# A change to a kernel

A Trainium2 kernel in raw Bass. Each change is traced through the code before it is run; then its result is given, and at the end why.

## The inputs

From the reference program:

~~~python
kernel_name = 'mk_prb_d1_jaxref_r8_6d6c79'
~~~

The reference program's inputs, by name, type and shape:

~~~text
L0_attn_x: float32 [4, 1024, 128]
L0_attn_in_proj_w: float32 [256, 128]
L0_attn_in_proj_b: float32 [256]
L0_attn_conv_w: float32 [128, 1, 4]
L0_attn_conv_b: float32 [128]
L0_attn_x_proj_w: float32 [96, 128]
L0_attn_x_proj_b: float32 [96]
L0_attn_dt_proj_w: float32 [128, 64]
L0_attn_dt_proj_b: float32 [128]
L0_attn_A_log: float32 [1, 16]
L0_attn_D_param: float32 [128]
L0_attn_out_proj_w: float32 [128, 128]
L0_attn_out_proj_b: float32 [128]
L0_attn_skip_proj_w: float32 [128, 128]
L0_attn_skip_proj_b: float32 [128]
L0_ffn_rms_w: float32 [128]
L0_ffn_gate_w: float32 [8, 128]
L0_ffn_W1: float32 [8, 128, 512]
L0_ffn_b1: float32 [8, 512]
L0_ffn_W2: float32 [8, 512, 128]
L0_ffn_b2: float32 [8, 128]
~~~

## The kernel

This version passes the check below. Parts that the changes do not touch are left out, as marked.

~~~python
from contextlib import ExitStack
import concourse.bass as bass
from concourse import mybir
F32 = mybir.dt.float32
BF16 = mybir.dt.bfloat16
I32 = mybir.dt.int32
ALU = mybir.AluOpType
ACT = mybir.ActivationFunctionType
AX_X = mybir.AxisListType.X
P = 128
B, T, D = 4, 1024, 128
N = 16
K = 4
R = 64
E, F = 8, 512
L = 512
HALVES = T // L
CH = B * HALVES
BPC = L // P
NB = CH * BPC
EC = P // N
UNITS = D // EC
UB = UNITS * HALVES
QUADS = 4
FC = F // P
TILES = NB + E - 1
TPB = TILES // (B - 1)
assert TPB * (B - 1) == TILES
LN_EPS, RMS_EPS = 1e-5, 1e-6
SOFTPLUS_CUT = 30.0
# ... lines 31 to 42 stand in the diff
                  ident_in, strict_in, sel_in, red_in, first_in, tile_in, out):
    pool_units = [w for w in range(UB) if w not in DVE_P]
    pool_last = [w for w in range(UB) if w not in DVE_P_LAST]
    NP, ND = len(pool_units), len(DVE_P)
    with ExitStack() as ctx:
        def sb(name, shape, dt=F32):
            return ctx.enter_context(nc.sbuf_tensor(name, shape, dt))
        def sem(name):
            return ctx.enter_context(nc.semaphore(name))
        acc = sb("acc", [P, NB, D])
        dd = sb("dd", [P, CH, 2, L])
        xc = sb("xc", [P, CH, L])
        sres = sb("sres", [P, CH, L])
        hst = sb("hst", [P, UNITS, L])
        xr = hst[:, UNITS // 2:UNITS, :].rearrange("p u (j d) -> p (u j) d", d=D)
        dbu = sb("dbu", [P, RING_B, L])
        ch_ = sb("ch", [P, RING_P, L])
        brep = sb("brep", [P, HALVES, L])
        crep = sb("crep", [P, HALVES, L])
        parts = sb("parts", [P, 3, 2 * L], BF16)
        rest = sb("rest", [P, 2 * L])
        stack = sb("stack", [P, HALVES, 2, 4, L], BF16)
        y1 = sb("y1", [P, L])
        yg = sb("yg", [P, L])
        wst = sb("wst", [P, 2, 2 * F])
        bst = sb("bst", [3, 2, F + D], BF16)
        xs = sb("xs", [P, 2, D])
        xsT = sb("xsT", [P, P])
        th = sb("th", [P, F])
        hid = sb("hid", [P, F])
        ysb = sb("ysb", [P, 2, D])
# ... lines 74 to 81 left out
        ident = sb("ident", [P, P])
# ... lines 83 to 89 left out
        wout = sb("wout", [P, D])
        wskip = sb("wskip", [P, D])
        wgate = sb("wgate", [P, E])
        col = sb("col", [P, 10 + K])
        lowb, rms, cw = col[0:R, 8:9], col[:, 9:10], col[:, 10:10 + K]
        ob = sb("ob", [2, D])
        nega = sb("nega", [P, 2])
        onesb = sb("onesb", [3, P], BF16)
# ... lines 98 to 104 left out
        cnt = sb("cnt", [P, 6, E])
        cnti = sb("cnti", [P, E], I32)
        posi = sb("posi", [P, NB], I32)
        tilec = sb("tilec", [1, TILES, E])
        tcmp = sb("tcmp", [1, TILES, E])
        tef = sb("tef", [1, TILES])
        tei = sb("tei", [1, TILES], I32)
        score = sb("score", [P, NB])
        zero = th
        bank = [ctx.enter_context(nc.psum_tensor(f"bank{i}", [P, 512], F32)) for i in range(8)]
        bank_d, bank_u, bank_y, bank_h, bank_m, bank_f = bank[0:2], bank[2:4], bank[4], bank[5], bank[6], bank[7]
        rows_in = nc.dram_tensor("rows_in", [TILES * P, D], F32, kind="Internal").ap()
        rows_out = nc.dram_tensor("rows_out", [TILES * P, D], F32, kind="Internal").ap()
        bias_parts = nc.dram_tensor("bias_parts", [E, 3, F + D], BF16, kind="Internal").ap()
        part_rows = nc.dram_tensor("part_rows", [D, 3, 2, L], BF16, kind="Internal").ap()
        x_in = [sem(f"x_in{c}") for c in range(CH)]
        consts_in = sem("consts_in")
        gate_in = sem("gate_in")
# ... lines 123 to 129 stand in the diff
        stack_in = sem("stack_in")
        out_stored = sem("out_stored")
        const_made = sem("const_made")
        zero_made = sem("zero_made")
        sel_made = sem("sel_made")
# ... lines 135 to 174 left out
        mulb = sem("mulb")
        scanned = sem("scanned")
        pool_p = sem("pool_p")
        dve_p = sem("dve_p")
        reduced = sem("reduced")
        y1_made = sem("y1_made")
        yg_made = sem("yg_made")
        proj_made = sem("proj_made")
        acc_added = sem("acc_added")
# ... lines 184 to 190 left out
        crep_ready = sem("crep_ready")
        xs_turned = sem("xs_turned")
        xs_copied = sem("xs_copied")
        hidden = sem("hidden")
        tanh_made = sem("tanh_made")
        gated = sem("gated")
        down = sem("down")
        ys_copied = sem("ys_copied")
        combined = sem("combined")
        CONSTS = [(win, w_in), (wx, w_x), (wdt, w_dt), (wout, w_out), (wskip, w_skip), (col, cols),
                  (ob, out_b2), (strict, strict_in), (sel, None),
                  (red, red_in), (first, first_in), (tilec, tile_in)]
# ... lines 203 to 209 stand in the diff
                return dd[:, c, :, :].rearrange("p w t -> p (w t)")
            return dd[:, bass.ds(c, 1), :, :].rearrange("p a w t -> p (a w t)")
        def row_of(tile, c):
            if isinstance(c, int):
                return tile[:, c, :]
            return tile[:, bass.ds(c, 1), :].rearrange("p a t -> p (a t)")
        def blocks_of(c):
            if isinstance(c, int):
                return acc[:, BPC * c:BPC * c + BPC, :]
            return acc[:, bass.ds(c * BPC, BPC), :]
        block = ctx.enter_context(nc.Block())
        @block.sync
        def _(sp):
            for credited, n in CREDITS:
                sp.sem_inc(credited, n)
            for c in range(CH):
                sp.dma_start(acc[:, BPC * c:BPC * c + BPC, :], x_blocks[:, BPC * c:BPC * c + BPC, :]).then_inc(x_in[c], 16)
                if c == 1:
                    sp.dma_start(ident[:, :], ident_in).then_inc(gate_in, 16)
                    sp.dma_start(wgate[:, :], w_gate).then_inc(gate_in, 16)
                    sp.dma_start(bb[:, 0, :], b1b2).then_inc(gate_in, 16)
            for dst, src in CONSTS:
                if src is None:
                    sp.dma_start(rest[:, 0:P], sel_in).then_inc(consts_in, 16)
                    continue
                sp.dma_start(dst[tuple(slice(None) for _ in dst.shape)], src).then_inc(consts_in, 16)
            sp.wait_ge(zero_made, 1)
# ... lines 237 to 240 left out
            sp.dma_start(rows_in[2 * TILES // 3 * P:, :].rearrange("(n p) d -> p n d", p=P),
                         zero[:, 0:P].unsqueeze(1).broadcast_to([P, TILES // 3, P])).then_inc(rows_zeroed, 16)
            sp.wait_ge(bsplit, 6)
            sp.dma_start(bias_parts, bbp[:, :, :]).then_inc(bias_stored, 16)
            def load_stack(c, h):
                sp.wait_ge(lo_made, c + 1)
                if not (isinstance(c, int) and c == 0):
                    sp.wait_ge(repd, UNITS * (c - 1) + 1)
                    sp.wait_ge(repu, UNITS * (c - 1) + 1)
                sp.dma_start(part_rows.rearrange("d k w t -> d (k w t)"),
                             parts[:, :, :].rearrange("p k t -> p (k t)")).then_inc(parts_stored, 16)
                sp.wait_ge(parts_stored, 16 * (c + 1))
                for q in range(QUADS):
                    for w in range(2):
                        src = part_rows[32 * q:32 * q + 32].rearrange("(m e) k w t -> (e k) w m t", m=4)
                        sp.dma_start(stack[32 * q:32 * q + 3 * EC, h, w, :, :], src[:, w, :, :]).then_inc(stack_in, 16)
            load_stack(0, 0)
# ... lines 258 to 285 stand in the diff
        def _(pool):
            pool.memset(zero[:, :], 0.0).then_inc(zero_made, 1)
            pool.memset(ones[:, :], 1.0).then_inc(const_made, 1)
            pool.memset(onesb[:, :], 1.0).then_inc(const_made, 1)
            for c in range(CH):
                pool.wait_ge(small, 12)
                pool.wait_ge(xn_made, BPC * (c + 1))
                pool.tensor_tensor(xr[:, BPC * c:BPC * c + BPC, :], xn[c % 2],
                                   sm[:, 9, BPC * c:BPC * c + BPC].unsqueeze(2).broadcast_to([P, BPC, D]),
                                   ALU.mult).then_inc(xr_made, 1)
            pool.wait_ge(xr_made, CH)
            pool.wait_ge(rows_zeroed, 48)
            pool.wait_ge(routed, 1)
            for j in range(NB):
                pool.indirect_dma_start(out=rows_in[:, :], out_offset=bass.IndirectOffsetOnAxis(ap=posi[:, j:j + 1], axis=0),
                                        in_=xr[:, j, :], in_offset=None).then_inc(scattered, 16)
            def split_rest(c):
                pool.wait_ge(hi_made, c + 1)
                pool.tensor_tensor(rest[:, :], dd_of(c), parts[:, 0, :], ALU.subtract).then_inc(rest_made, 1)
            def split_lo(c):
                pool.wait_ge(mid_made, c + 1)
                pool.tensor_tensor(parts[:, 2, :], rest[:, :], parts[:, 1, :], ALU.subtract).then_inc(lo_made, 1)
# ... lines 308 to 341 stand in the diff
                act.wait_ge(small, n)
                act.activation(lg, src, ACT.Ln).then_inc(ln_made, 1)
                act.wait_ge(ln_made, 1 if n == 1 else 3)
                act.activation(guess, lg, ACT.Exp, scale=-0.5).then_inc(ln_made, 1)
# ... lines 346 to 348 left out
            act.activation(nega[:, 0:1], col[:, 5:6], ACT.Exp).then_inc(expa_made, 1)
            act.activation(sel[:, :], rest[:, 0:P], ACT.Copy).then_inc(sel_made, 1)
            for c in range(CH):
                act.wait_ge(xt_turned, c + 1)
                act.activation(dd[:, c, 1, :], bank[c % 2][:, :], ACT.Copy).then_inc(xt_copied, 1)
# ... lines 354 to 357 left out
                act.activation(xin[c % 2][:, K - 1:], bank[5][:, :], ACT.Identity, bias=col[:, 0:1]).then_inc(xin_copied, 1)
# ... lines 359 to 361 left out
                act.activation(conv[c % 2], xin[c % 2][:, K - 1:], ACT.Identity, bias=col[:, 2:3],
                               scale=cw[:, K - 1:K]).then_inc(tap_made, 1)
                act.wait_ge(inres_made, c + 1)
                act.activation(sres[:, c, :], bank[6][:, :], ACT.Silu, bias=col[:, 1:2]).then_inc(sres_made, 1)
                if c >= 1:
                    act.wait_ge(conv_step, 3 * c)
                    act.activation(xc[:, c - 1, :], conv[(c - 1) % 2], ACT.Silu).then_inc(xc_made, 1)
            act.wait_ge(conv_step, 3 * CH)
            act.activation(xc[:, CH - 1, :], conv[(CH - 1) % 2], ACT.Silu).then_inc(xc_made, 1)
# ... lines 371 to 387 left out
            def split_hi(c):
                act.wait_ge(du_made, CH)
                if not (isinstance(c, int) and c == 0):
                    act.wait_ge(parts_stored, 16 * c)
                act.activation(parts[:, 0, :], dd_of(c), ACT.Copy).then_inc(hi_made, 1)
            def split_mid(c):
                act.wait_ge(rest_made, c + 1)
                act.activation(parts[:, 1, :], rest[:, :], ACT.Copy).then_inc(mid_made, 1)
            def brep_copy(c, h):
                act.wait_ge(brep_mm, c + 1)
                if not (isinstance(c, int) and c == 0):
                    act.wait_ge(mulb, UNITS * (c - 1) + 1 + BANKS)
                act.activation(brep[:, h, :], bank_f[:, :], ACT.Identity, bias=col[:, 6:7]).then_inc(brep_ready, 1)
            def crep_copy(c, h):
                act.wait_ge(crep_mm, c + 1)
                if not (isinstance(c, int) and c == 0):
                    act.wait_ge(reduced, 4 * (c - 1) + GROUPS)
                act.activation(crep[:, h, :], bank_f[:, :], ACT.Identity, bias=col[:, 7:8]).then_inc(crep_ready, 1)
            def decay(b, w):
                act.wait_ge(repd, b * UB + w + 1)
                act.activation(bank_d[w % 2][:, :], bank_d[w % 2][:, :], ACT.Exp, scale=nega[:, 1:2]).then_inc(exped, 1)
            act.wait_ge(nega_made, 1)
            split_hi(0)
            brep_copy(0, 0)
            act.wait_ge(bias_stored, 16)
            crep_copy(0, 0)
# ... lines 414 to 455 stand in the diff
            def stat(ins):
                steps[0] += 1
                ins.then_inc(small, 1)
                dve.wait_ge(small, steps[0])
            dve.memset(xin[0][:, 0:K - 1], 0.0).then_inc(pad_made, 1)
            for j in range(NB):
                if j % BPC == 0:
                    dve.wait_ge(x_in[j // BPC], 16)
                dve.bn_stats(stats[:, j, :], acc[:, j, :]).then_inc(stat_made, 1)
            dve.wait_ge(stat_made, NB)
            for j in range(NB):
                dve.bn_aggr(mv[:, j, :], stats[:, j, :]).then_inc(aggregated, 1)
            dve.wait_ge(aggregated, NB)
            var = mv[:, :, 1]
            stat(dve.tensor_scalar(sm[:, 0, :], var, LN_EPS, None, ALU.add))
            def newton(value, guess, tmp, result):
                stat(dve.tensor_tensor(tmp, guess, guess, ALU.mult))
                stat(dve.tensor_tensor(tmp, tmp, value, ALU.mult))
# ... lines 474 to 480 left out
            def normalise(c):
# ... lines 482 to 484 left out
                for j in range(BPC):
                    n = BPC * c + j
                    dve.tensor_scalar(xn[c % 2][:, j, :], acc[:, n, :], mv[:, n, 0:1], sm[:, 4, n:n + 1],
                                      ALU.subtract, ALU.mult).then_inc(xn_made, 1)
# ... lines 489 to 494 left out
            dve.tensor_scalar(wgate[:, :], wgate[:, :], rms, None, ALU.mult).then_inc(gatew_made, 1)
# ... lines 496 to 507 left out
            dve.tensor_scalar(nega[:, 1:2], nega[:, 0:1], -1.0, None, ALU.mult).then_inc(nega_made, 1)
            def convolve(c):
# ... lines 510 to 514 left out
                for n, k in enumerate(range(K - 2, -1, -1)):
                    if n:
                        dve.wait_ge(conv_step, 3 * c + n)
                    dve.scalar_tensor_tensor(out=conv[c % 2], in0=xin[c % 2][:, k:k + L], scalar=cw[:, k:k + 1],
                                             in1=conv[c % 2], op0=ALU.mult, op1=ALU.add).then_inc(conv_step, 1)
# ... lines 520 to 567 left out
            dve.tensor_scalar(tei[:, :], tef[:, :], float(E - 1), None, ALU.min).then_inc(routed, 1)
            def cut(c):
# ... lines 570 to 572 left out
                dve.tensor_scalar(soft_z[c % 2], bank[c % 2][:, :], col[:, 3:4], SOFTPLUS_CUT, ALU.add, ALU.min).then_inc(z_made, 1)
            cut(0)
            for c in range(CH):
# ... lines 576 to 578 left out
                dve.scalar_tensor_tensor(out=dd[:, c, 0, :], in0=bank[c % 2][:, :], scalar=col[:, 3:4], in1=soft_l[c % 2],
                                         op0=ALU.add, op1=ALU.max).then_inc(delta_made, 1)
                if c >= 1:
                    dve.wait_ge(delta_made, c)
                    dve.tensor_tensor(dd[:, c - 1, 1, :], dd[:, c - 1, 0, :], xc[:, c - 1, :], ALU.mult).then_inc(du_made, 1)
            dve.wait_ge(delta_made, CH)
            dve.tensor_tensor(dd[:, CH - 1, 1, :], dd[:, CH - 1, 0, :], xc[:, CH - 1, :], ALU.mult).then_inc(du_made, 1)
            def drive(b, w):
                h, u = divmod(w, UNITS)
                dve.wait_ge(repu, b * UB + w + 1)
                dve.wait_ge(brep_ready, b * HALVES + h + 1)
                dve.tensor_tensor(dbu[:, w % RING_B, :], bank_u[w % 2][:, :], brep[:, h, :], ALU.mult).then_inc(mulb, 1)
            def scan(b, w, last):
                h, u = divmod(w, UNITS)
                dve.wait_ge(exped, b * UB + w + 1)
                dve.wait_ge(mulb, b * UB + w + 1 + BANKS)
                v, units_p, units_d = (w - UNITS, pool_last, DVE_P_LAST) if last and w >= UNITS else (w - UNITS, pool_units, DVE_P)
                back = 0 if v >= 0 else 1
                v %= UB
                if v in units_d:
                    dve.wait_ge(dve_p, (b - back) * ND + before(units_d, v) + 1 + ND)
                else:
                    dve.wait_ge(pool_p, (b - back) * NP + before(units_p, v) + 1 + NP)
                if w == UNITS // 2:
                    dve.wait_ge(scattered, 16 * NB)
                start = hst[:, u, L - 1:L] if h else 0.0
                dve.tensor_tensor_scan(hst[:, u, :], bank_d[w % 2][:, :], dbu[:, w % RING_B, :], start,
                                       ALU.mult, ALU.add).then_inc(scanned, 1)
            drive(0, 0)
            drive(0, 1)
            def combine(j):
# ... lines 610 to 655 stand in the diff
                pe.wait_ge(xn_made, BPC * (c + 1))
                if c >= 2:
                    pe.wait_ge(xt_copied, c - 1)
                for j in range(BPC):
                    mm = pe.transpose(bank[c % 2][:, P * j:P * j + P], xn[c % 2][:, j, :], ident[:, :])
                mm.then_inc(xt_turned, 1)
            pe.wait_ge(gate_in, 48)
            turn(0)
            for c in range(CH):
                if c + 1 < CH:
# ... lines 666 to 674 left out
                pe.matmul(bank[5][:, :], win[:, 0:D], xt, start=True, stop=True).then_inc(inx_made, 1)
                if c >= 1:
                    pe.wait_ge(sres_made, c)
                pe.matmul(bank[6][:, :], win[:, D:2 * D], xt, start=True, stop=True).then_inc(inres_made, 1)
                if c >= 2:
                    pe.wait_ge(skip_added, c - 1)
                for j in range(BPC):
                    o = bank[2 + c % 2][:, P * j:P * j + P]
                    pe.matmul(o, ones[0:2, :], ob[:, :], start=True, stop=False)
                    mm = pe.matmul(o, xt[:, P * j:P * j + P], wskip[:, :], start=False, stop=True)
                mm.then_inc(skip_made, 1)
                for j in range(BPC):
                    n = BPC * c + j
                    mm = pe.matmul(bank[4][:, E * n:E * n + E], xt[:, P * j:P * j + P], wgate[:, :], start=True, stop=True)
                mm.then_inc(gate_made, 1)
            pe.wait_ge(route, 9)
            pe.wait_ge(skip_added, CH)
# ... lines 692 to 694 left out
            def low_rank(c):
# ... lines 696 to 698 left out
                pe.matmul(bank[7][0:R, :], wx[:, 0:R], xc[:, c, :], start=True, stop=True).then_inc(low_made, 1)
# ... lines 700 to 707 left out
            def brep_matmul(c):
                if isinstance(c, int) and c == 0:
                    pe.wait_ge(low_copied, CH)
                else:
                    pe.wait_ge(acc_added, c - 1 + 1)
                pe.matmul(bank_f[:, :], wx[:, R:R + P], row_of(xc, c), start=True, stop=True).then_inc(brep_mm, 1)
            def crep_matmul(c):
                pe.wait_ge(brep_ready, c + 1)
                pe.matmul(bank_f[:, :], wx[:, R + P:R + 2 * P], row_of(xc, c), start=True, stop=True).then_inc(crep_mm, 1)
            def rep_u(b, w):
                h, u = divmod(w, UNITS)
                m, q = divmod(u, QUADS)
                if u == 0:
                    pe.wait_ge(stack_in, 16 * 2 * QUADS * (b * HALVES + h + 1))
                pe.wait_ge(mulb, b * UB + w - 1 + BANKS)
                rows = slice(32 * q, 32 * q + 3 * EC)
                pe.matmul(bank_u[w % 2][:, :], sel[rows, :], stack[rows, h, 1, m, :], start=True, stop=True,
                          tile_position=(32 * q, 0)).then_inc(repu, 1)
            def rep_d(b, w):
                h, u = divmod(w, UNITS)
                m, q = divmod(u, QUADS)
                pe.wait_ge(scanned, b * UB + w - 1 + BANKS)
                rows = slice(32 * q, 32 * q + 3 * EC)
                pe.matmul(bank_d[w % 2][:, :], sel[rows, :], stack[rows, h, 0, m, :], start=True, stop=True,
                          tile_position=(32 * q, 0)).then_inc(repd, 1)
            brep_matmul(0)
            crep_matmul(0)
            pe.wait_ge(du_made, CH)
# ... lines 736 to 743 stand in the diff
                units_p, units_d = (pool_last, DVE_P_LAST) if last else (pool_units, DVE_P)
                pe.wait_ge(pool_p, b * NP + before(units_p, end) + NP)
                pe.wait_ge(dve_p, b * ND + before(units_d, end) + ND)
                if m == 0:
                    pe.wait_ge(y1_made, c + 1)
                for q in range(QUADS):
# ... lines 750 to 806 stand in the diff
    from concourse.bass_utils import run_bass_kernel_spmd as run
    a = {k: np.asarray(v) for k, v in inputs.items()}
    at = lambda n: a["L0_attn_" + n]
    ff = lambda n: a["L0_ffn_" + n]
    xp = at("x_proj_w").T
    xb = at("x_proj_b")
    cols = np.stack([at("in_proj_b")[:D], at("in_proj_b")[D:], at("conv_b"), at("dt_proj_b"), at("D_param"),
# ... lines 814 to 816 left out
    w2 = ff("W2").reshape(E, FC, P, D).transpose(0, 2, 1, 3).reshape(E, P, FC * D)
# ... lines 818 to 844 left out
~~~

## The check

Each version is built for the chip and then run in the instruction-level simulator with its race detector on. The run must end, and the outputs must be finite and agree with the reference within bounds. A version can fail by a data race, a semaphore race, a deadlock, NaN or inf, wrong values, a read of memory that it has not written, or a refusal by the build. The simulator fills memory that was never written with NaN and refuses most reads of bytes that still belong to an earlier tile.

## Change 1, to the kernel above

~~~diff
--- before.py
+++ after.py
@@ -31,12 +31,29 @@
 RING_B, RING_P = 4, 8
 GAT = 4
 AHEAD = 2
+HEAD = 4
+assert HEAD <= UNITS
 DVE_P = {15, 31, 14, 30}
-DVE_P_LAST = {15, 31, 14, 30, 1, 3, 5, 7, 9, 11, 13, 17, 19, 21, 23, 25, 27, 29}
-def slot_turn(i): return 2 * i + 2
-def slot_hidden(i): return 2 * i + 3
-def slot_gate(i): return 2 * i + 4
-def slot_down(i): return 2 * i + 5
+DVE_P_LAST = {15, 31, 14, 30, 5, 7, 9, 11, 13, 17, 19, 21, 23, 25, 27, 29}
+assert all(w >= HEAD for w in DVE_P | DVE_P_LAST)
+def slot_turn(i): return 2 * i + 3 if i else HEAD
+def slot_hidden(i): return 2 * i + 5
+def slot_down(i): return 2 * i + 6
+SLOT_HI, SLOT_REST, SLOT_MID, SLOT_LO, SLOT_STACK, SLOT_B, SLOT_C = 1, 2, 4, 5, 7, 4, 8
+def batches(engine, slot):
+    for w in range(HEAD):
+        slot(0, w, True, False)
+    with engine.Fori(0, B - 1) as b:
+        for w in range(HEAD, UB):
+            slot(b, w, False, False)
+        for w in range(HEAD):
+            slot(b + 1, w, False, False)
+    for w in range(HEAD, UB):
+        slot(B - 1, w, False, True)
+def gathers(w):
+    if w < HEAD:
+        return []
+    return [2 * (w - HEAD), 2 * (w - HEAD) + 1] if w < 2 * HEAD else [w]
 def before(units, w):
     return sum(1 for x in units if x < w)
 def block_program(nc, x, w_in, w_x, w_dt, w_out, w_skip, w_gate, w_exp, b1b2, cols, out_b2,
@@ -123,7 +140,9 @@
         rows_zeroed = sem("rows_zeroed")
         bias_stored = sem("bias_stored")
         scattered = sem("scattered")
-        tile_in_s = [sem(f"tile_in{i}") for i in range(2)]
+        tile_x_in = [sem(f"tile_x_in{i}") for i in range(2)]
+        tile_w1_in = [sem(f"tile_w1_in{i}") for i in range(2)]
+        tile_w2_in = [sem(f"tile_w2_in{i}") for i in range(2)]
         ys_stored = [sem(f"ys_stored{i}") for i in range(2)]
         gathered = [sem(f"gathered{i}") for i in range(GAT)]
         parts_stored = sem("parts_stored")
@@ -203,7 +222,8 @@
         x_blocks = x.rearrange("b (n p) d -> p (b n) d", p=P)
         out_blocks = out.rearrange("b (n p) d -> p (b n) d", p=P)
         BANKS, GROUPS, SLOTS = 2, 2, 2
-        CREDITS = [(scanned, BANKS), (mulb, BANKS), (reduced, GROUPS), (down, SLOTS), (gated, 1), (acc_added, 1),
+        CREDITS = [(scanned, BANKS), (mulb, BANKS), (reduced, GROUPS), (down, SLOTS), (hidden, SLOTS), (xs_turned, SLOTS),
+                   (gated, 1), (acc_added, 1),
                    (y1_made, 1), (ys_copied, 1), (pool_p, NP), (dve_p, ND), (ys_stored[0], 16), (ys_stored[1], 16)]
         def dd_of(c):
             if isinstance(c, int):
@@ -258,28 +278,47 @@
             sp.wait_ge(bias_stored, 16)
             sp.wait_ge(scattered, 16 * NB)
             sp.wait_ge(routed, 2)
-            def load_tile(b, i):
-                t = b * TPB + i
-                s = i % 2
+            def load_rows(b, i):
+                t, s = b * TPB + i, i % 2
+                sp.wait_ge(xs_turned, t + (1 if i else 2))
+                sp.dma_start(xs[:, s, :], rows_in[bass.ds(t * P, P), :]).then_inc(tile_x_in[s], 16)
+            def load_weights(b, i):
+                t, s = b * TPB + i, i % 2
+                e = sp.value_load(tei[0:1, bass.ds(t, 1)], min_val=0, max_val=E - 1)
+                weights = w_exp[bass.ds(e, 1)].rearrange("a p f -> p (a f)")
+                biases = bias_parts[bass.ds(e, 1)].rearrange("a k f -> k (a f)")
+                sp.wait_ge(hidden, t + (1 if i else 2))
+                sp.dma_start(wst[:, s, 0:F], weights[:, 0:F]).then_inc(tile_w1_in[s], 16)
+                sp.dma_start(bst[:, s, 0:F], biases[:, 0:F]).then_inc(tile_w1_in[s], 16)
                 sp.wait_ge(down, t + (1 if i else 2))
-                e = sp.value_load(tei[0:1, bass.ds(t, 1)], min_val=0, max_val=E - 1)
-                sp.dma_start(wst[:, s, :], w_exp[bass.ds(e, 1)].rearrange("a p f -> p (a f)")).then_inc(tile_in_s[s], 16)
-                sp.dma_start(bst[:, s, :], bias_parts[bass.ds(e, 1)].rearrange("a k f -> k (a f)")).then_inc(tile_in_s[s], 16)
-                sp.dma_start(xs[:, s, :], rows_in[bass.ds(t * P, P), :]).then_inc(tile_in_s[s], 16)
+                sp.dma_start(wst[:, s, F:], weights[:, F:]).then_inc(tile_w2_in[s], 16)
+                sp.dma_start(bst[:, s, F:], biases[:, F:]).then_inc(tile_w2_in[s], 16)
+            def store_rows(b, i):
+                t, s = b * TPB + i, i % 2
+                sp.wait_ge(ys_copied, t + 1 + 1)
+                sp.dma_start(rows_out[bass.ds(t * P, P), :], ysb[:, s, :]).then_inc(ys_stored[s], 16)
             def batch(b, last):
                 for w in range(UB):
                     h, u = divmod(w, UNITS)
-                    if u == 13 and not (last and h == HALVES - 1):
+                    if not last:
+                        if w == 0:
+                            load_rows(b, 0)
+                        for i in range(TPB):
+                            if w == (2 * i + 2 if i > 1 else i):
+                                load_weights(b, i)
+                                if i + 1 < TPB:
+                                    load_rows(b, i + 1)
+                            if w == slot_down(i):
+                                store_rows(b, i)
+                    if u == SLOT_STACK and not (last and h == HALVES - 1):
                         load_stack(b * HALVES + h + 1, (h + 1) % 2)
-                    if not last:
-                        for i in range(TPB):
-                            if w == max(0, slot_down(i - 2) if i > 1 else 0):
-                                load_tile(b, i)
             with sp.Fori(0, B - 1) as b:
                 batch(b, False)
             batch(B - 1, True)
             for c in range(CH):
                 sp.wait_ge(combined, BPC * (c + 1))
+                if c == CH - 1:
+                    sp.wait_ge(acc_added, CH + 1)
                 sp.dma_start(out_blocks[:, BPC * c:BPC * c + BPC, :], acc[:, BPC * c:BPC * c + BPC, :]).then_inc(out_stored, 16)
             sp.wait_ge(out_stored, 16 * CH)
         @block.gpsimd
@@ -308,34 +347,30 @@
             pool.wait_ge(sel_made, 1)
             split_rest(0)
             split_lo(0)
-            def batch(b, last):
-                units = pool_last if last else pool_units
-                for w in range(UB):
-                    h, u = divmod(w, UNITS)
-                    c = b * HALVES + h
-                    more = not (last and h == HALVES - 1)
-                    if u == 3 and more:
-                        split_rest(c + 1)
-                    if u == 8 and more:
-                        split_lo(c + 1)
-                    if w in units:
-                        pool.wait_ge(scanned, b * UB + w + 1 + 2)
-                        pool.wait_ge(crep_ready, c + 1)
-                        pool.wait_ge(reduced, 4 * c + u // 4 - 1 + 2)
-                        pool.tensor_tensor(ch_[:, u % RING_P, :], hst[:, u, :], crep[:, h, :], ALU.mult).then_inc(pool_p, 1)
-                    if last:
-                        j = w
-                        if j == 0:
-                            for s in range(2):
-                                pool.wait_ge(ys_stored[s], 16 * (((TPB + 1 - s) // 2) * (B - 1) + 1))
+            def slot(b, w, first_one, last):
+                h, u = divmod(w, UNITS)
+                c = b * HALVES + h
+                more = not (last and h == HALVES - 1)
+                if u == SLOT_REST and more:
+                    split_rest(c + 1)
+                if u == SLOT_LO and more:
+                    split_lo(c + 1)
+                if w in (pool_last if last else pool_units):
+                    pool.wait_ge(scanned, b * UB + w + 1 + BANKS)
+                    pool.wait_ge(crep_ready, c + 1)
+                    pool.wait_ge(reduced, 4 * c + u // 4 - 1 + GROUPS)
+                    pool.tensor_tensor(ch_[:, u % RING_P, :], hst[:, u, :], crep[:, h, :], ALU.mult).then_inc(pool_p, 1)
+                if last:
+                    if w == HEAD:
+                        for s in range(2):
+                            pool.wait_ge(ys_stored[s], 16 * (((TPB + 1 - s) // 2) * (B - 1) + 1))
+                    for j in gathers(w):
                         if j >= GAT:
                             pool.wait_ge(combined, j - GAT + 1)
                         pool.indirect_dma_start(out=gat[:, j % GAT, :], out_offset=None, in_=rows_out[:, :],
                                                 in_offset=bass.IndirectOffsetOnAxis(ap=posi[:, j:j + 1], axis=0)
                                                 ).then_inc(gathered[j % GAT], 16)
-            with pool.Fori(0, B - 1) as b:
-                batch(b, False)
-            batch(B - 1, True)
+            batches(pool, slot)
         @block.scalar
         def _(act):
             def rsqrt_guess(n, src, lg, guess):
@@ -414,42 +449,40 @@
             split_mid(0)
             decay(0, 0)
             decay(0, 1)
-            def batch(b, last):
-                for w in range(UB):
-                    h, u = divmod(w, UNITS)
-                    c = b * HALVES + h
-                    more = not (last and h == HALVES - 1)
-                    hn = (h + 1) % 2
-                    if more and u == 2:
-                        split_hi(c + 1)
-                    if more and u == 7:
-                        split_mid(c + 1)
-                    if more and u == 4:
-                        brep_copy(c + 1, hn)
-                    if more and u == 9:
-                        crep_copy(c + 1, hn)
-                    if not last:
-                        for i in range(TPB):
-                            t = b * TPB + i
-                            if w == slot_turn(i):
-                                act.wait_ge(xs_turned, t + 1)
-                                act.activation(xsT[:, :], bank_m[:, 0:P], ACT.Copy, scale=rms).then_inc(xs_copied, 1)
-                            if w == slot_hidden(i):
-                                act.wait_ge(hidden, t + 1)
-                                act.wait_ge(gated, t + 1)
-                                act.activation(th[:, :], bank_h[:, :], ACT.Tanh, scale=0.5).then_inc(tanh_made, 1)
-                            if w == slot_down(i):
-                                s = i % 2
-                                act.wait_ge(down, t + 1 + 2)
-                                act.wait_ge(ys_stored[s], 16 * (b * ((TPB + 1 - s) // 2) + i // 2 + 1))
-                                act.activation(ysb[:, s, :], bank_m[:, P:2 * P], ACT.Copy).then_inc(ys_copied, 1)
-                                act.wait_ge(ys_copied, t + 1 + 1)
-                                act.dma_start(rows_out[bass.ds(t * P, P), :], ysb[:, s, :]).then_inc(ys_stored[s], 16)
-                    if not (last and w + AHEAD >= UB):
-                        decay(b, w + AHEAD) if w + AHEAD < UB else decay(b + 1, w + AHEAD - UB)
-            with act.Fori(0, B - 1) as b:
-                batch(b, False)
-            batch(B - 1, True)
+            def slot(b, w, first_one, last):
+                h, u = divmod(w, UNITS)
+                c = b * HALVES + h
+                more = not (last and h == HALVES - 1)
+                hn = (h + 1) % 2
+                if w + AHEAD < UB:
+                    decay(b, w + AHEAD)
+                elif not last:
+                    decay(b + 1, w + AHEAD - UB)
+                if not last:
+                    for i in range(TPB):
+                        t, s = b * TPB + i, i % 2
+                        if w == slot_hidden(i):
+                            act.wait_ge(hidden, t + 1 + SLOTS)
+                            act.wait_ge(gated, t + 1)
+                            act.activation(th[:, :], bank_h[:, :], ACT.Tanh, scale=0.5).then_inc(tanh_made, 1)
+                    for i in range(TPB):
+                        t, s = b * TPB + i, i % 2
+                        if w == slot_turn(i):
+                            act.wait_ge(xs_turned, t + 1 + SLOTS)
+                            act.activation(xsT[:, :], bank_m[:, 0:P], ACT.Copy, scale=rms).then_inc(xs_copied, 1)
+                        if w == slot_down(i):
+                            act.wait_ge(down, t + 1 + SLOTS)
+                            act.wait_ge(ys_stored[s], 16 * (b * ((TPB + 1 - s) // 2) + i // 2 + 1))
+                            act.activation(ysb[:, s, :], bank_m[:, P:2 * P], ACT.Copy).then_inc(ys_copied, 1)
+                if more and u == SLOT_HI:
+                    split_hi(c + 1)
+                if more and u == SLOT_MID:
+                    split_mid(c + 1)
+                if more and u == SLOT_B:
+                    brep_copy(c + 1, hn)
+                if more and u == SLOT_C:
+                    crep_copy(c + 1, hn)
+            batches(act, slot)
         @block.vector
         def _(dve):
             steps = [0]
@@ -610,46 +643,57 @@
                 dve.wait_ge(gathered[j % GAT], 16 * (j // GAT + 1))
                 dve.scalar_tensor_tensor(out=acc[:, j, :], in0=gat[:, j % GAT, :], scalar=score[:, j:j + 1],
                                          in1=acc[:, j, :], op0=ALU.mult, op1=ALU.add).then_inc(combined, 1)
-            def batch(b, last):
-                for w in range(UB):
-                    h, u = divmod(w, UNITS)
-                    c = b * HALVES + h
-                    scan(b, w, last)
-                    if w + AHEAD < UB:
-                        drive(b, w + AHEAD)
-                    elif not last:
-                        drive(b + 1, w + AHEAD - UB)
-                    if not last:
-                        for i in range(TPB):
-                            if w == slot_gate(i):
-                                t = b * TPB + i
-                                dve.wait_ge(tanh_made, t + 1)
-                                dve.wait_ge(down, t + SLOTS)
-                                dve.scalar_tensor_tensor(out=hid[:, :], in0=th[:, :], scalar=1.0, in1=bank_h[:, :],
-                                                         op0=ALU.add, op1=ALU.mult).then_inc(gated, 1)
-                    elif w >= 2 and w - 2 < NB - BPC:
-                        combine(w - 2)
-                    if w in (DVE_P_LAST if last else DVE_P):
-                        dve.wait_ge(scanned, b * UB + w + 1 + BANKS)
-                        dve.wait_ge(crep_ready, c + 1)
-                        dve.wait_ge(reduced, 4 * c + u // 4 - 1 + GROUPS)
-                        dve.tensor_tensor(ch_[:, u % RING_P, :], hst[:, u, :], crep[:, h, :], ALU.mult).then_inc(dve_p, 1)
-                    if u == UNITS - 1:
-                        dve.wait_ge(reduced, 4 * (c + 1) + GROUPS)
-                        dve.scalar_tensor_tensor(out=y1[:, :], in0=row_of(xc, c), scalar=col[:, 4:5], in1=bank_y[:, :],
-                                                 op0=ALU.mult, op1=ALU.add).then_inc(y1_made, 1)
-                        dve.wait_ge(y1_made, c + 1 + 1)
-                        dve.tensor_tensor(yg[:, :], y1[:, :], row_of(sres, c), ALU.mult).then_inc(yg_made, 1)
-                        dve.wait_ge(proj_made, c + 1)
-                        dve.tensor_tensor(blocks_of(c), blocks_of(c), bank_f[:, :].rearrange("p (j d) -> p j d", d=D),
-                                          ALU.add).then_inc(acc_added, 1)
+            def add_skip(c):
+                dve.wait_ge(reduced, 4 * (c + 1) + GROUPS)
+                dve.scalar_tensor_tensor(out=y1[:, :], in0=row_of(xc, c), scalar=col[:, 4:5], in1=bank_y[:, :],
+                                         op0=ALU.mult, op1=ALU.add).then_inc(y1_made, 1)
+            def gate_sum(c):
+                dve.wait_ge(y1_made, c + 1 + 1)
+                dve.wait_ge(proj_made, c)
+                dve.tensor_tensor(yg[:, :], y1[:, :], row_of(sres, c), ALU.mult).then_inc(yg_made, 1)
+            def add_projection(c):
+                dve.wait_ge(proj_made, c + 1)
+                dve.tensor_tensor(blocks_of(c), blocks_of(c), bank_f[:, :].rearrange("p (j d) -> p j d", d=D),
+                                  ALU.add).then_inc(acc_added, 1)
+            def slot(b, w, first_one, last):
+                h, u = divmod(w, UNITS)
+                c = b * HALVES + h
+                scan(b, w, last)
+                ends = u < HEAD and not (first_one and h == 0)
+                if ends and u == 2:
+                    gate_sum(c - 1)
+                if not last:
+                    for i in range(TPB):
+                        if w == slot_down(i):
+                            t = b * TPB + i
+                            dve.wait_ge(tanh_made, t + 1)
+                            dve.wait_ge(down, t + SLOTS)
+                            dve.scalar_tensor_tensor(out=hid[:, :], in0=th[:, :], scalar=1.0, in1=bank_h[:, :],
+                                                     op0=ALU.add, op1=ALU.mult).then_inc(gated, 1)
+                if w + AHEAD < UB:
+                    drive(b, w + AHEAD)
+                elif not last:
+                    drive(b + 1, w + AHEAD - UB)
                 if last:
-                    dve.wait_ge(acc_added, CH + 1)
-                    for j in range(NB - BPC if UB - 2 >= NB - BPC else UB - 2, NB):
+                    for j in gathers(w - 2):
                         combine(j)
-            with dve.Fori(0, B - 1) as b:
-                batch(b, False)
-            batch(B - 1, True)
+                if w in (DVE_P_LAST if last else DVE_P):
+                    dve.wait_ge(scanned, b * UB + w + 1 + BANKS)
+                    dve.wait_ge(crep_ready, c + 1)
+                    dve.wait_ge(reduced, 4 * c + u // 4 - 1 + GROUPS)
+                    dve.tensor_tensor(ch_[:, u % RING_P, :], hst[:, u, :], crep[:, h, :], ALU.mult).then_inc(dve_p, 1)
+                if ends and u == 1:
+                    add_skip(c - 1)
+                if ends and u == 3:
+                    add_projection(c - 1)
+            batches(dve, slot)
+            for w in (UB - 2, UB - 1):
+                for j in gathers(w):
+                    combine(j)
+            add_skip(CH - 1)
+            gate_sum(CH - 1)
+            dve.wait_ge(combined, NB)
+            add_projection(CH - 1)
         @block.tensor
         def _(pe):
             def turn(c):
@@ -736,8 +780,9 @@
             pe.wait_ge(routed, 2)
             pe.wait_ge(sel_made, 1)
             for w in range(AHEAD):
+                rep_d(0, w)
                 rep_u(0, w)
-                rep_d(0, w)
+            rep_u(0, AHEAD)
             def reduce(b, h, m, last):
                 c = b * HALVES + h
                 end = h * UNITS + 4 * m + 4
@@ -750,57 +795,74 @@
                     mm = pe.matmul(bank_y[32 * q:32 * q + 32, :], red[:, m, :], ch_[:, (4 * m + q) % RING_P, :],
                                    start=(m == 0), stop=(m == 3), tile_position=(0, 32 * q))
                 mm.then_inc(reduced, 1)
-            def batch(b, last):
-                for w in range(UB):
-                    h, u = divmod(w, UNITS)
-                    c = b * HALVES + h
-                    more = not (last and h == HALVES - 1)
-                    nxt = (b, w + AHEAD) if w + AHEAD < UB else (b + 1, w + AHEAD - UB)
-                    if not (last and w + AHEAD >= UB):
-                        rep_u(*nxt)
-                    if more and u == 3:
-                        brep_matmul(c + 1)
-                    if more and u == 8:
-                        crep_matmul(c + 1)
-                    if u in (6, 10, 14):
-                        reduce(b, h, u // 4 - 1 if u != 14 else 2, last)
-                    if not last:
-                        for i in range(TPB):
-                            t, s = b * TPB + i, i % 2
-                            if w == slot_down(i):
-                                pe.wait_ge(gated, t + 1 + 1)
-                                pe.wait_ge(ys_copied, t + 1)
-                                if i + 1 < TPB:
-                                    pe.wait_ge(xs_copied, t + 2)
-                                pe.matmul(bank_m[:, P:2 * P], onesb[:, :], bst[:, s, F:F + D], start=True, stop=False)
-                                for f in range(FC):
-                                    mm = pe.matmul(bank_m[:, P:2 * P], hid[:, P * f:P * f + P],
-                                                   wst[:, s, F + D * f:F + D * f + D], start=False, stop=(f == FC - 1))
-                                mm.then_inc(down, 1)
-                            if w == slot_turn(i):
-                                pe.wait_ge(tile_in_s[s], 48 * (b * ((TPB + 1 - s) // 2) + i // 2 + 1))
-                                pe.wait_ge(ys_copied, t if i else t + 1)
-                                pe.transpose(bank_m[:, 0:P], xs[:, s, :], ident[:, :]).then_inc(xs_turned, 1)
-                            if w == slot_hidden(i):
-                                pe.wait_ge(xs_copied, t + 1)
-                                pe.wait_ge(gated, t + 1)
-                                for f in range(FC):
-                                    o = bank_h[:, P * f:P * f + P]
-                                    pe.matmul(o, bst[:, s, P * f:P * f + P], onesb[:, :], start=True, stop=False)
-                                    mm = pe.matmul(o, wst[:, s, P * f:P * f + P], xsT[:, :], start=False, stop=True)
-                                mm.then_inc(hidden, 1)
-                    if not (last and w + AHEAD >= UB):
-                        rep_d(*nxt)
-                    if u == UNITS - 1:
-                        reduce(b, h, 3, last)
-                        pe.wait_ge(yg_made, c + 1)
-                        pe.wait_ge(crep_ready, (c + 2) if more else CH)
-                        for j in range(BPC):
-                            mm = pe.matmul(bank_f[:, P * j:P * j + P], yg[:, P * j:P * j + P], wout[:, :], start=True, stop=True)
-                        mm.then_inc(proj_made, 1)
-            with pe.Fori(0, B - 1) as b:
-                batch(b, False)
-            batch(B - 1, True)
+            def project(c):
+                pe.wait_ge(yg_made, c + 1)
+                pe.wait_ge(crep_ready, c + 2 if not isinstance(c, int) or c < CH - 1 else CH)
+                for j in range(BPC):
+                    mm = pe.matmul(bank_f[:, P * j:P * j + P], yg[:, P * j:P * j + P], wout[:, :], start=True, stop=True)
+                mm.then_inc(proj_made, 1)
+            def turn_rows(b, i):
+                t, s = b * TPB + i, i % 2
+                pe.wait_ge(tile_x_in[s], 16 * (b * ((TPB + 1 - s) // 2) + i // 2 + 1))
+                pe.wait_ge(ys_copied, t if i else t + 1)
+                pe.transpose(bank_m[:, 0:P], xs[:, s, :], ident[:, :]).then_inc(xs_turned, 1)
+            def make_hidden(b, i):
+                t, s = b * TPB + i, i % 2
+                pe.wait_ge(tile_w1_in[s], 32 * (b * ((TPB + 1 - s) // 2) + i // 2 + 1))
+                pe.wait_ge(xs_copied, t + 1)
+                pe.wait_ge(gated, t + 1)
+                for f in range(FC):
+                    o = bank_h[:, P * f:P * f + P]
+                    pe.matmul(o, bst[:, s, P * f:P * f + P], onesb[:, :], start=True, stop=False)
+                    mm = pe.matmul(o, wst[:, s, P * f:P * f + P], xsT[:, :], start=False, stop=True)
+                mm.then_inc(hidden, 1)
+            def make_down(b, i):
+                t, s = b * TPB + i, i % 2
+                pe.wait_ge(tile_w2_in[s], 32 * (b * ((TPB + 1 - s) // 2) + i // 2 + 1))
+                pe.wait_ge(ys_copied, t + 1)
+                if i + 1 < TPB:
+                    pe.wait_ge(xs_copied, t + 2)
+                pe.wait_ge(gated, t + 1 + 1)
+                pe.matmul(bank_m[:, P:2 * P], onesb[:, :], bst[:, s, F:F + D], start=True, stop=False)
+                for f in range(FC):
+                    mm = pe.matmul(bank_m[:, P:2 * P], hid[:, P * f:P * f + P],
+                                   wst[:, s, F + D * f:F + D * f + D], start=False, stop=(f == FC - 1))
+                mm.then_inc(down, 1)
+            def slot(b, w, first_one, last):
+                h, u = divmod(w, UNITS)
+                c = b * HALVES + h
+                more = not (last and h == HALVES - 1)
+                ends = u < HEAD and not (first_one and h == 0)
+                for ahead, rep in ((AHEAD, rep_d), (AHEAD + 1, rep_u)):
+                    if w + ahead < UB:
+                        rep(b, w + ahead)
+                    elif not last:
+                        rep(b + 1, w + ahead - UB)
+                if more and u == SLOT_B:
+                    brep_matmul(c + 1)
+                if more and u == SLOT_C:
+                    crep_matmul(c + 1)
+                if u in (6, 10, 14):
+                    reduce(b, h, (u - 6) // 4, last)
+                if ends and u == 0:
+                    if h:
+                        reduce(b, h - 1, 3, last)
+                    else:
+                        reduce(b - 1, HALVES - 1, 3, last)
+                if ends and u == 2:
+                    project(c - 1)
+                if not last:
+                    for i in range(TPB):
+                        if w == slot_hidden(i):
+                            make_hidden(b, i)
+                        if w == slot_down(i):
+                            make_down(b, i)
+                    for i in range(TPB):
+                        if w == slot_turn(i):
+                            turn_rows(b, i)
+            batches(pe, slot)
+            reduce(B - 1, HALVES - 1, 3, True)
+            project(CH - 1)
 def kernel(**inputs):
     import numpy as np
     import concourse.bacc as bacc
~~~

### Trace

1. The diff, hunk by hunk.
   - Constants: HEAD, new `slot_*` maps, `SLOT_*`, `batches`, `gathers`; DVE_P_LAST loses 1 and 3.
   - Semaphores: `tile_in_s` splits into `tile_x_in`, `tile_w1_in`, `tile_w2_in`; CREDITS gains `hidden` +2 and `xs_turned` +2.
   - SP: `load_rows`, `load_weights` and `store_rows` on xs, wst, bst, ysb, rows_out; the last output store also waits `acc_added`.
   - Pool: same work by slot; gathers start at w = 4 of the last batch.
   - ACT: slots reordered; the ysb store leaves this queue.
   - DVE: y1, yg and the projection add move to u = 1, 2, 3 of the next half; the last ones go to the tail.
   - PE: prologue order of `rep_d` and `rep_u` reversed, `rep_u` runs three ahead, `reduce` and `project` move into the next half, tile stages split.

2. Trip structure. UNITS = 16, UB = 32, NB = 32, TILES = 39, TPB = 13. `batches` emits slots 0..3 of batch 0, then for b = 0, 1, 2 slots 4..31 of b and 0..3 of b+1, then 4..31 of batch 3. Every (b, w) occurs once. Slots 0..3 of batch 3 run with `last` False. Does that disturb the unit counts? No: no member of DVE_P or DVE_P_LAST is below 4, so `before(units, w)` is w for w ≤ 4 under both lists. Closed by `assert all(w >= HEAD for w in DVE_P | DVE_P_LAST)`.

3. xs slots. `sp.wait_ge(xs_turned, t + (1 if i else 2))` carries a credit of 2. For i = 2 of batch 0, t = 2 and the threshold 3 means one turn, tile 0, the earlier owner of slot 0. For b = 1, i = 0, t = 13 and 15 means 13 turns, so tile 12 has left slot 0. For i = 1, t = 14 and 15 again means 13 turns; the earlier owner of slot 1 was tile 11. The reuse is ordered.

4. Weight counts. Two DMAs credit `tile_w1_in[s]` with 16 each, and PE waits `32 * (b * ((TPB + 1 - s) // 2) + i // 2 + 1)`. Slot 0 has 7 tiles a batch and slot 1 has 6. Tile (1,0) expects 32*8 = 256, the eighth pair. Can a later pair supply part of the count? The next pair in a slot follows `sp.wait_ge(hidden, ...)`, which a matmul behind the previous count increments. w2 has the same shape through `down`. The first halves `0:F` and second halves `F:` do not overlap. No semaphore race here.

5. SP progress. At w = 1 SP issues `load_rows(b, 2)`, which needs the turn of tile 0 at PE slot 4. At w = 6 it stores tile 0, then `load_weights(b, 2)` needs hidden(0) at slot 5 and down(0) at slot 6. `load_stack` at w = 7 therefore follows PE slot 6, while PE first needs the next stack at w = 13, where `rep_u` asks for w = 16. At w = 23 SP is behind down(8) at slot 22, and PE needs the following half at w = 29. Tile i's weights follow down(i-2) at slot 2i+2 and are used at 2i+5. No cycle appears.

6. ysb. `sp.wait_ge(ys_copied, t + 1 + 1)` with credit 1 means t+1 copies. ACT's `ys_stored[s]` wait counts earlier stores plus the credit of 16. Gathers at w = 4 wait for 16*(21+1) and 16*(18+1), all 39 stores. Ordered.

7. bank_f. `project(c)` at u = 2 of the next half waits `crep_ready` c+2, so both copies for c+1 have left the bank. `add_projection(c)` follows at u = 3. `brep_matmul(c+2)` at u = 4 waits `acc_added` c+2, which with credit 1 is c+1 additions, c included. yg is rewritten only after `dve.wait_ge(proj_made, c)`. These close.

8. Tail. `gathers(w - 2)` plus the loop over (30, 31) yields combines 0..31 in order: w = 4..7 give 0..7, then 8..31. The final `add_projection(7)` waits `combined` at 32, and the last output store waits `acc_added` at 9, which is 8 additions plus the credit. Closed.

9. Prologue on PE. The new lines are `rep_d(0, w)`, `rep_u(0, w)` for w = 0, 1, then `rep_u(0, AHEAD)`. `rep_d` reads `stack[rows, h, 0, m, :]`. Which wait covers the DMAs that write it? The only PE wait on `stack_in` in the pair is in `rep_u`: `if u == 0: pe.wait_ge(stack_in, 16 * 2 * QUADS * (...))`. `rep_d` waits only for `scanned`, threshold 0 - 1 + 2 = 1 at w = 0, already met by the credit of 2. Formerly `rep_u(0, 0)` stood first, so its wait for 128 covered `rep_d(0, 0)` in the same stream. It now stands behind it.

10. Could an earlier PE wait order the read indirectly? Before the loop PE passes `du_made` CH, `routed` 2, `sel_made` 1 and, in `crep_matmul(0)`, `brep_ready` 1. ACT gives `brep_ready` after `split_hi(0)` and `brep_copy(0, 0)`. The stack DMAs come later: Pool `split_rest(0)`, ACT `split_mid(0)`, Pool `split_lo(0)`, then SP waits `lo_made` 1, stores `parts`, waits `parts_stored` 16, and only then issues eight DMAs into `stack`. None of PE's waits follows from those DMAs. `sel_made` comes from the ACT copy of sel, `du_made` and the printed `routed` increment from DVE. Nothing orders the stack writes before this read.

11. Timing. PE needs one bank copy and one matmul after `split_hi`. The DMA path needs three more 1024-column passes and two DMA stages in sequence; the DMA page of the Trainium skill puts a fixed cost of about 2 µs on each transfer. So `rep_d(0, 0)` reads stack bytes before SP's DMAs land, most likely before they are issued. In-loop trips are safe: at w = 13 `rep_u` for w = 16 waits, and `rep_d` for it comes at w = 14. Only the prologue read of unit 0 is exposed; `rep_d(0, 1)` follows the wait of `rep_u(0, 0)`.

12. Kind of failure. The read of `stack[0:24, 0, 0, 0, :]` by PE and the DMA write to the same bytes have no order between them, which is a data race in SBUF. The same read also takes unwritten bytes, which the simulator holds as NaN, so NaN through bank_d, the exponential and the scan would be the rival symptom. No printed line fills `stack` beforehand.

13. Forecast: the slot, tile and projection counts hold; the swapped prologue leaves `rep_d(0, 0)` ahead of the only `stack_in` wait. The fault stands on every schedule. The race detector should name it as unordered access to `stack`, with NaN or a never-written read as the less likely first report.

Verdict before the run: it fails with a data race (chance of passing: 4 in 100).

### Result

The version read memory that it had not written, or went out of bounds.

~~~text
RuntimeError: Attempt to read data for sbuf tensor stack (id: 17) accessed memory that's uninitialized
~~~

## Trying a fix

Steps 9 to 11 found this fault. The message names tensor `stack`: `rep_d(0, 0)` reads `stack[rows, 0, 0, 0, :]` before the `stack_in` wait for 128 inside `rep_u(0, 0)`. The repair puts that wait first again in the prologue and keeps the extra `rep_u(0, AHEAD)`.

~~~diff
--- before.py
+++ after.py
@@ -781,6 +781,6 @@
             pe.wait_ge(sel_made, 1)
             for w in range(AHEAD):
+                rep_u(0, w)
                 rep_d(0, w)
-                rep_u(0, w)
             rep_u(0, AHEAD)
             def reduce(b, h, m, last):
~~~

With `rep_u(0, 0)` first, PE passes 128 on `stack_in` before either matmul reads `stack`. No cycle arises: the first stack load waits for neither `repu` nor `repd`, and `rep_u(0, 2)` needs only `drive(0, 0)`. Later halves keep their order, `rep_u` at u = 13 and `rep_d` at u = 14. The remaining risk is a second fault in the moved tile or projection stages that the early stop hid; the printed counts close, so a pass is likely. Chance of passing: 87 in 100.

The patched version passed the check.

The run confirms that the `stack` read now comes after its data, and the patched version passes; it was not run on a chip. The patch cures the fault by restoring the order of the two prologue calls. It gives up only the `rep_d`-first order there. `rep_u` still runs three ahead and the in-loop order stays. A `stack_in` wait placed before the prologue loop would also serve and keep the new order.

## Why change 1 failed

Each PE read of bytes that a DMA writes must be ordered after that DMA, by a wait of its own or by one that stands earlier on the same engine; the rule comes from the code and the message. Before the change, the wait in the first `rep_u` also held back every later PE instruction, so `rep_d` needed none of its own.

A chip would be exposed too: the DMA page of the Trainium skill states that landed data is known only by the full semaphore count, so the matmul could take stale bytes. Not run on a chip.

The trace in hindsight. Steps 9 to 11 reached the cause, but step 12 chose the wrong label. It called the failure "a data race in SBUF" and took NaN as "the rival symptom"; step 13 ranked a never-written read as the less likely report. It was assumed, without a check, that the race detector would report before the read itself.

Step 11 already held the contrary evidence: the DMAs are most likely not yet issued at the read. If `stack` has no writer yet when PE reads, the read of unwritten bytes is the event met first, and the stated check lists "a read of memory that it has not written" as its own failure. A conflict between two accesses needs the later DMA as well.

Two phrases need care. In step 2, `before(units, w)` is w for w ≤ 4 only for the two Pool lists; for DVE_P and DVE_P_LAST it is 0, and the conclusion stands, since each pair agrees there. In step 8, `w = 4..7` must be read as the argument of `gathers`: DVE calls `gathers(w - 2)`, so it makes combines 0..7 in its slots 6..9.

To carry over. When a change reorders two calls on one engine, check which of them carries the wait that the other relied on; if the writer cannot yet have been issued at the exposed read and nothing filled those bytes earlier, expect an unwritten read before a race report.
